# A change to a kernel

A Trainium2 kernel in raw Bass for eight cores. Each change is traced through the code before it is run; then its result is given, and at the end why.

## The inputs

From the reference program:

~~~python
kernel_name = 'mk_adj_preln_d2_adj_512_b2dbd4'
~~~

The reference program's inputs, by name, type and shape, before any split over the cores:

~~~text
x: float32 [64, 256, 512]
adj: float32 [256, 256]
L0_gnn_Wq: float32 [512, 512]
L0_gnn_bq: float32 [512]
L0_gnn_Wk: float32 [512, 512]
L0_gnn_bk: float32 [512]
L0_gnn_Wv: float32 [512, 512]
L0_gnn_bv: float32 [512]
L0_gnn_Wo: float32 [512, 512]
L0_gnn_bo: float32 [512]
L1_gnn_weight: float32 [512, 512]
L1_gnn_bias: float32 [512]
~~~

## The kernel

This version passes the check below. Parts that the changes do not touch are left out, as marked.

~~~python
from contextlib import ExitStack
import numpy as np
import concourse.bass as bass
from concourse import mybir
from concourse.bacc import Bacc
from concourse.bass_utils import run_bass_kernel_spmd
F32 = mybir.dt.float32
F32R = mybir.dt.float32r
ALU = mybir.AluOpType
ACT = mybir.ActivationFunctionType
P = 128
EPS = 1e-5
MASK = 1e9
HUGE = 3.0e38
def adjacency_layers(nc, x, adj, Wq, bq, Wk, bk, Wv, bv, Wo, bo, W1, b1, out):
    NB, N, D = x.shape
    H = 8
    HD = D // H
    NT = N // P
    DC = D // P
    PAIRS = H // 2
    LAST = NB * PAIRS - 1
    RING = 5
    SCALE = 1.0 / HD ** 0.5
    WARM, KEEP_WARM = 28, 4
    W1_STEP = 6
    assert HD * 2 == P and PAIRS == DC and NT == 2 and N * 2 == D and SCALE == 0.125 and NB >= 6
    FRONT, BACK, ALL_K = range(0, DC // 2), range(DC // 2, DC), range(DC)
    def product_of(g):
        i, c = divmod(g, PAIRS)
        early = {0: ("v0", 0, ALL_K), 1: ("v0", 1, ALL_K), 2: ("v", 1, FRONT), 3: ("v", 1, BACK),
                 4: ("wo", 0, FRONT), 5: ("wo", 0, BACK), 6: ("v", 2, FRONT), 7: ("v", 2, BACK),
                 8: ("wo", 1, FRONT), 9: ("wo", 1, BACK)}
        if g in early:
            return early[g]
        if i == NB - 1 and c >= 1:
            return [("wo", i - 1, FRONT), ("wo", i - 1, BACK), ("w1", i - 2, ALL_K)][c - 1]
        return [("v", i, ALL_K), ("wo", i - 1, ALL_K), ("y", i - 2, range(NT)), ("w1", i - 2, ALL_K)][c]
    def finished_in(g):
        kind, n, chunks = product_of(g)
        return (kind, n) if chunks[-1] == (NT if kind == "y" else DC) - 1 else None
    HALVES_OF_FRONTS = 2 * (sum(3 if n in (0, 1) else 1 for n in range(NB - 2)) + 2)
    BEFORE = {}
# ... lines 44 to 48 left out
    with ExitStack() as ctx:
        def sb(name, shape, dt=F32):
            return ctx.enter_context(nc.sbuf_tensor(name, shape, dt))
        def sem(name):
            return ctx.enter_context(nc.semaphore(name))
        def split_pair(name, shape):
            return sb(name + "_hi", shape, F32R), sb(name + "_lo", shape, F32R)
        wq, wk, wv, wo, w1 = (split_pair(n, [P, DC, D]) for n in ("wq", "wk", "wv", "wo", "w1"))
        adjT = split_pair("adjT", [P, NT, N])
        mask = sb("mask", [P, NT, N])
        obias = sb("obias", [P, D])
        ident = sb("ident", [P, P])
# ... lines 61 to 68 left out
        adjn = xr[:, RING - 1, 0, :].rearrange("p (t m) -> p t m", t=NT)
        h = sb("h", [P, NT, D])
        hT = split_pair("hT", [P, DC, N])
        K_HI, K_LO, Q_HI, Q_LO = range(4)
        qk = sb("qk", [P, 2, 4, N], F32R)
# ... lines 74 to 77 left out
        prob = sb("prob", [P, 2, NT, N])
        total = sb("total", [P, 2 * NT])
        rtotal = sb("rtotal", [P, 2 * NT])
        pT = split_pair("pT", [P, 2, NT, N])
# ... lines 82 to 88 left out
        def bank(name):
            return ctx.enter_context(nc.psum_tensor(name, [P, 512], F32))
        dense = [bank(f"dense{b}") for b in range(4)]
        score = [bank(f"score{e}") for e in range(2)]
        probT = [bank(f"probT{e}") for e in range(2)]
        def banks_of(kind, n):
            if kind in ("ht", "adj") or (kind, n) in (("wo", NB - 1), ("w1", NB - 1)):
                return score
            if kind == "qk":
                return probT if n == 1 else dense[0:2]
            if (kind, n) in (("y", NB - 3), ("w1", NB - 3), ("y", NB - 1)):
                return dense[0:2]
            return dense[2:4]
# ... lines 102 to 105 left out
        adj_loaded, bias_loaded, bo_loaded, b1_loaded = (sem(n) for n in ("adj_loaded", "bias_loaded", "bo_loaded", "b1_loaded"))
        WHOLE = slice(0, DC)
        COLS = [(WHOLE, slice(c * P, (c + 1) * P)) for c in range(PAIRS)]
        CHUNKS = [(slice(c, c + 1), slice(0, D)) for c in range(DC)]
        ROWS = [(slice(0, DC // 2), slice(0, D)), (slice(DC // 2, DC), slice(0, D))]
        x_stage = xr[:, 2:4, :, :].rearrange("p a b d -> p (a b) d")
        WEIGHTS = {
# ... lines 113 to 124 left out
        bias_turned, bias_cols_ready, bias_ready = sem("bias_turned"), sem("bias_cols_ready"), sem("bias_ready")
        def hT_of(n):
            if n != 1:
                return hT
            return tuple(w1[0][:, k * NT:(k + 1) * NT, :].rearrange("p a (b n) -> p (a b) n", n=N) for k in range(2))
        def yT_of(n):
            return hT if n == NB - 2 else yT
        KINDS = ("qk", "v0", "v", "wo", "ht", "adj", "w1", "y")
        filled = {k: sem(f"{k}_filled") for k in KINDS}
        hi_done = {k: sem(f"{k}_hi_done") for k in ("qk", "v0", "v", "ht", "adj", "y")}
        drained = {k: sem(f"{k}_drained") for k in KINDS}
        half_through = {k: sem(f"{k}_half_through") for k in KINDS + ("turn", "attend")}
        score_filled, logit_ready, exp_done = sem("score_filled"), sem("logit_ready"), sem("exp_done")
        rtotal_ready, prob_ready = sem("rtotal_ready"), sem("prob_ready")
        probT_filled, pT_hi_done, pT_ready = sem("probT_filled"), sem("pT_hi_done"), sem("pT_ready")
        attn_filled, orest_ready, omain_ready = sem("attn_filled"), sem("orest_ready"), sem("omain_ready")
        oT_hi_done, oT_ready = sem("oT_hi_done"), sem("oT_ready")
        stats1, mv1_ready, rs1_ready, h_ready, xc_ready = (sem(n) for n in ("stats1", "mv1_ready", "rs1_ready", "h_ready", "xc_ready"))
# ... lines 143 to 145 left out
        def f32(ap):
            return ap.bitcast(F32)
        def flat(ap):
            return ap.rearrange("p a b -> p (a b)")
        def half_of(e):
            return slice(e * HD, (e + 1) * HD)
        block = ctx.enter_context(nc.Block())
        WIDE = {("ht", 0), ("qk", 0), ("qk", 1), ("wo", NB - 1), ("w1", NB - 2), ("y", NB - 1), ("w1", NB - 1)}
        def count_of(n, part):
            return 2 * n + part + 1
        def v_count(i):
            return count_of(i - 1, 1)
        LAST_PIECES = [(0, slice(0, D), score[0][:, :]), (1, slice(0, N), score[1][:, 0:N]), (1, slice(N, D), probT[0][:, 0:N])]
        def filled_count(kind, n, part):
            if kind == "v":
                return v_count(n)
            return count_of(n, part) if (kind, n) in WIDE else count_of(n, 1)
        def chunks_of(part):
            return slice(2 * part, 2 * part + 2)
        @block.sync
        def _(sp):
            def load_x(b):
                sp.dma_start(xr[:, b % RING, :, :], x[b].rearrange("(t p) d -> p t d", p=P)).then_inc(x_loaded[b % RING], 16)
            def load_w(name, k):
                _, source, _, staged, pieces = WEIGHTS[name]
                rows, cols = pieces[k]
                sp.dma_start(staged[:, rows, cols], source.rearrange("(c p) n -> p c n", p=P)[:, rows, cols]).then_inc(w_loaded[name][k], 16)
            sp.dma_start(xr[:, 0, 0, :], x[0, 0:P, :]).then_inc(x0_first_loaded, 16)
            sp.dma_start(xr[:, 0, 1, :], x[0, P:N, :]).then_inc(x_loaded[0], 16)
            load_w("wq", 0)
            load_w("wk", 0)
            for n, b in enumerate((bq, bk, bv)):
                sp.dma_start(bias_rows[n * DC:(n + 1) * DC, :], b.rearrange("(c p) -> c p", p=P)).then_inc(bias_loaded, 16)
            load_w("wq", 1)
            load_w("wk", 1)
            sp.dma_start(adjn[:, :, :], adj.rearrange("(t p) m -> p t m", p=P)).then_inc(adj_loaded, 16)
            load_w("wq", 2)
            load_w("wk", 2)
            load_w("wv", 0)
            load_w("wv", 1)
            load_x(1)
            load_w("wq", 3)
            load_w("wk", 3)
            def load_w_after(name, before):
                for k in range(len(w_lo[before])):
                    sp.wait_ge(w_lo[before][k], 1)
                for k in range(DC):
                    load_w(name, k)
            def store_out(b):
                sp.wait_ge(drained["w1"], b * NT + NT)
                sp.dma_start(out[b].rearrange("(t p) d -> p t d", p=P), xr[:, b % RING, :, :]).then_inc(x_stored[b % RING], 16)
            load_w_after("wo", "wq")
            load_w_after("w1", "wk")
            for k in range(len(w_lo["wv"])):
                sp.wait_ge(w_lo["wv"][k], 1)
            load_x(2)
            load_x(3)
            for g in range(1, LAST):
                i, c = divmod(g, PAIRS)
                if g == 3:
                    sp.wait_ge(mask_ready, 1)
                    sp.wait_ge(filled["adj"], 2)
                    load_x(RING - 1)
                if c == 0 and i >= 3:
                    store_out(i - 3)
                if c == 0 and i >= 3 and i - 3 + RING < NB:
                    sp.wait_ge(x_stored[(i - 3) % RING], ((i - 3) // RING) * 16 + 16)
                    load_x(i - 3 + RING)
            for b in range(NB - 3, NB - 1):
                store_out(b)
            b = NB - 1
            for k, (t, columns, acc) in enumerate(LAST_PIECES):
                sp.wait_ge(drained["w1"], b * NT + k + 1)
                sp.dma_start(out[b, t * P:(t + 1) * P, columns], xr[:, b % RING, t, columns]).then_inc(last_stored, 16)
            for r in range(RING):
                sp.wait_ge(x_stored[r], 16 * len(range(r, NB - 1, RING)))
            sp.wait_ge(last_stored, len(LAST_PIECES) * 16)
# ... lines 223 to 230 left out
            def scales(mv, mv_ready, ve, var_ready, rs, rs_ready, n, tiles):
                own = slice(tiles[0], tiles[-1] + 1)
                pool.wait_ge(mv_ready, n * NT + tiles[-1] + 1)
                pool.tensor_tensor(ve[:, own], mv[:, own, 1], eps[:, own], ALU.add).then_inc(var_ready, len(tiles))
                pool.wait_ge(var_ready, n * NT + tiles[-1] + 1)
                pool.tensor_tensor(rs[:, own], ve[:, own], nhalf[:, own], ALU.pow).then_inc(rs_ready, len(tiles))
            def shifts(mv, rs, rs_ready, nm, nm_ready, n, tiles):
                pool.wait_ge(rs_ready, n * NT + tiles[-1] + 1)
                for t in tiles:
                    pool.tensor_scalar(nm[:, t:t + 1], mv[:, t, 0:1], rs[:, t:t + 1], -1.0, ALU.mult, ALU.mult).then_inc(nm_ready, 1)
            def weight_lo(name, k):
                w, _, _, staged, pieces = WEIGHTS[name]
                rows, cols = pieces[k]
                pool.wait_ge(w_hi[name][k], 1)
                pool.tensor_tensor(w[1][:, rows, cols], staged[:, rows, cols], f32(w[0][:, rows, cols]),
                                   ALU.subtract).then_inc(w_lo[name][k], 1)
            def oT_lo(g):
                pool.wait_ge(oT_hi_done, g + 1)
                c = g % PAIRS
                pool.tensor_tensor(oT[1][:, c, :], omain[:, :], f32(oT[0][:, c, :]), ALU.subtract).then_inc(oT_ready, 1)
            def add_bo(n):
                pool.wait_ge(h_ready, (n + 1) * NT)
                for t in range(NT):
                    pool.tensor_tensor(xr[:, n % RING, t, :], xr[:, n % RING, t, :], obias[:, :], ALU.add).then_inc(xc_ready, 1)
            def add_b1(n):
                pool.wait_ge(z_ready, (n + 1) * NT)
                for t in range(NT):
                    pool.tensor_tensor(xr[:, n % RING, t, :], xr[:, n % RING, t, :], b1bias, ALU.add).then_inc(xb_ready, 1)
            def h2_lo(n):
                pool.wait_ge(h2_hi_done, (n + 1) * NT)
                for t in range(NT):
                    pool.tensor_tensor(h2[1][:, t, :], z[:, t, :], f32(h2[0][:, t, :]), ALU.subtract).then_inc(h2_ready, 1)
# ... lines 263 to 317 left out
        def _(act):
            def weight_hi(name, k):
                w, _, scale, staged, pieces = WEIGHTS[name]
                rows, cols = pieces[k]
                act.wait_ge(w_loaded[name][k], 16)
                act.activation(w[0][:, rows, cols], staged[:, rows, cols], ACT.Copy, scale=scale).then_inc(w_hi[name][k], 1)
            def hi_of(kind, n, part):
                acc = banks_of(kind, n)[part]
                act.wait_ge(filled[kind], filled_count(kind, n, part))
                if kind == "qk":
                    c, ring = n % PAIRS, n % 2
                    if n >= 2:
                        act.wait_ge(score_filled, (n - 1) * 2)
                    bias = bias_cols[:, DC + c:DC + c + 1] if part == 1 else bqs[:, c:c + 1]
                    act.activation(qk[:, ring, K_HI if part == 1 else Q_HI, :], acc[:, 0:N], ACT.Identity,
                                   bias=bias).then_inc(hi_done[kind], 1)
                elif kind == "v0":
                    act.activation(v[:, 0, part, n * PAIRS:(n + 1) * PAIRS, 0, :], acc[:, 0:N].rearrange("p (h d) -> p h d", h=PAIRS),
                                   ACT.Copy).then_inc(hi_done[kind], 1)
                elif kind == "v":
                    act.activation(v[:, n % 2, part, :, 0, :], acc[:, :].rearrange("p (h d) -> p h d", h=H), ACT.Copy).then_inc(hi_done[kind], 1)
                elif kind == "ht":
                    act.activation(flat(hT_of(n)[0][:, chunks_of(part), :]), acc[:, :], ACT.Relu).then_inc(hi_done[kind], 1)
                elif kind == "adj":
                    act.activation(adjT[0][:, part, :], acc[:, 0:N], ACT.Copy).then_inc(hi_done[kind], 1)
                elif kind == "y":
                    act.activation(flat(yT_of(n)[0][:, chunks_of(part), :]), acc[:, :], ACT.Copy).then_inc(hi_done[kind], 1)
            def hi_of_both(kind, n):
                if kind in hi_done:
                    for part in range(2):
                        hi_of(kind, n, part)
            def pT_hi(g):
                act.wait_ge(probT_filled, (g + 1) * 2)
                for e in range(2):
                    act.activation(flat(pT[0][:, e, :, :]), probT[e][:, :], ACT.Copy).then_inc(pT_hi_done, 1)
            def orest_of(g):
                act.wait_ge(attn_filled, (g + 1) * 2)
                for e in range(2):
                    act.activation(orest[half_of(e), :], probT[e][HD:P, 0:N], ACT.Copy).then_inc(orest_ready, 1)
            def oT_hi(g):
                act.wait_ge(omain_ready, (g + 1) * 2)
                act.activation(oT[0][:, g % PAIRS, :], omain[:, :], ACT.Copy).then_inc(oT_hi_done, 1)
            def normalised(n, t):
                act.wait_ge(nm2_ready, n * NT + t + 1)
                act.activation(z[:, t, :], xr[:, n % RING, t, :], ACT.Relu, bias=nm2[:, t:t + 1], scale=rs2[:, t:t + 1]).then_inc(z_ready, 1)
            def h2_hi(n, t):
                act.wait_ge(z_ready, n * NT + t + 1)
                act.activation(h2[0][:, t, :], z[:, t, :], ACT.Relu).then_inc(h2_hi_done, 1)
            act.wait_ge(nm1_ready, 1)
            act.activation(h[:, 0, :], xr[:, 0, 0, :], ACT.Identity, bias=nm1[:, 0:1], scale=rs1[:, 0:1]).then_inc(h_first_ready, 1)
# ... lines 368 to 381 left out
            for g in range(LAST + 1):
# ... lines 383 to 385 left out
                if g >= 2:
                    if c == 2 and i >= 1:
                        if i == NB - 1:
                            act.wait_ge(half_through["wo"], HALVES_OF_FRONTS)
                        else:
                            act.wait_ge(filled["wo"], i * 2)
# ... lines 392 to 441 left out
        def _(dve):
            def lo(out_lo, acc, hi, inc, op0=ALU.add):
                return dve.scalar_tensor_tensor(out=out_lo, in0=acc, scalar=0.0, in1=hi, op0=op0,
                                                op1=ALU.subtract).then_inc(inc, 1)
            def weight_lo(name, k):
                w, _, scale, staged, pieces = WEIGHTS[name]
                rows, cols = pieces[k]
                dve.wait_ge(w_hi[name][k], 1)
                dve.scalar_tensor_tensor(out=w[1][:, rows, cols], in0=staged[:, rows, cols], scalar=scale,
                                         in1=f32(w[0][:, rows, cols]), op0=ALU.mult, op1=ALU.subtract).then_inc(w_lo[name][k], 1)
            def mean_variance(st, stats, mv, mv_ready, n, tiles):
                dve.wait_ge(stats, n * NT + tiles[-1] + 1)
                for t in tiles:
                    dve.bn_aggr(mv[:, t, :], st[:, t, :]).then_inc(mv_ready, 1)
            def statistics1(n):
                dve.wait_ge(x_loaded[n % RING], (n // RING) * 16 + 16)
                for t in range(NT):
                    dve.bn_stats(st1[:, t, :], xr[:, n % RING, t, :]).then_inc(stats1, 1)
            def statistics2(n):
                dve.wait_ge(drained["wo"], (n + 1) * 2)
                dve.wait_ge(z_ready, n * NT)
                for t in range(NT):
                    dve.bn_stats(st2[:, t, :], xr[:, n % RING, t, :]).then_inc(stats2, 1)
            def normalise(dst, src, mv, rs, rs_ready, done, n):
                dve.wait_ge(rs_ready, (n + 1) * NT)
                for t in range(NT):
                    dve.tensor_scalar(dst[:, t, :], src[:, t, :], mv[:, t, 0:1], rs[:, t:t + 1],
                                      ALU.subtract, ALU.mult).then_inc(done, 1)
            def drain(kind, n, part):
                acc = banks_of(kind, n)[part]
                if kind in hi_done:
                    dve.wait_ge(hi_done[kind], count_of(n - 1 if kind == "v" else n, part))
                else:
                    dve.wait_ge(filled[kind], filled_count(kind, n, part))
                if kind == "qk":
                    c, ring = n % PAIRS, n % 2
# ... lines 478 to 482 left out
                    heads = slice(n * PAIRS, (n + 1) * PAIRS)
                    lo(v[:, 0, part, heads, 1, :], acc[:, 0:N].rearrange("p (h d) -> p h d", h=PAIRS),
                       f32(v[:, 0, part, heads, 0, :]), drained[kind])
                elif kind == "v":
                    lo(v[:, n % 2, part, :, 1, :], acc[:, :].rearrange("p (h d) -> p h d", h=H),
                       f32(v[:, n % 2, part, :, 0, :]), drained[kind])
                elif kind == "ht":
                    lo(flat(hT_of(n)[1][:, chunks_of(part), :]), acc[:, :], flat(f32(hT_of(n)[0][:, chunks_of(part), :])), drained[kind], op0=ALU.max)
                elif kind == "adj":
                    lo(adjT[1][:, part, :], acc[:, 0:N], f32(adjT[0][:, part, :]), drained[kind])
                elif kind == "y":
                    lo(flat(yT_of(n)[1][:, chunks_of(part), :]), acc[:, :], flat(f32(yT_of(n)[0][:, chunks_of(part), :])), drained[kind])
                else:
                    dve.wait_ge({"wo": xc_ready, "w1": xb_ready}[kind], count_of(n, part))
                    dve.tensor_tensor(xr[:, n % RING, part, :], acc[:, :], xr[:, n % RING, part, :], ALU.add).then_inc(drained[kind], 1)
            def drain_both(kind, n):
                for part in range(2):
                    drain(kind, n, part)
            def row_sums(g, e):
                dve.wait_ge(exp_done, (g * 2 + e + 1) * NT)
                dve.reciprocal(rtotal[:, e * NT:(e + 1) * NT], total[:, e * NT:(e + 1) * NT]).then_inc(rtotal_ready, 1)
            def pT_lo(g, e):
                dve.wait_ge(pT_hi_done, g * 2 + e + 1)
                lo(flat(pT[1][:, e, :, :]), probT[e][:, :], flat(f32(pT[0][:, e, :, :])), pT_ready)
            def h2_lo(n, t):
                dve.wait_ge(h2_hi_done, n * NT + t + 1)
                lo(h2[1][:, t, :], z[:, t, :], f32(h2[0][:, t, :]), h2_ready, op0=ALU.max)
            def omain_of(g):
                c = g % PAIRS
                dve.wait_ge(orest_ready, (g + 1) * 2)
                if g >= 1:
                    dve.wait_ge(oT_ready, g)
                for e in range(2):
                    own = half_of(e)
                    dve.scalar_tensor_tensor(out=omain[own, :], in0=probT[e][0:HD, 0:N],
                                             scalar=bias_cols[own, 2 * DC + c:2 * DC + c + 1], in1=orest[own, :],
                                             op0=ALU.add, op1=ALU.add).then_inc(omain_ready, 1)
            dve.memset(f32(warm), 0.0).then_inc(warm_ready, 1)
            dve.wait_ge(x0_first_loaded, 16)
# ... lines 522 to 526 left out
            dve.wait_ge(rs1_ready, NT)
            dve.tensor_scalar(h[:, 1, :], xr[:, 0, 1, :], mv1[:, 1, 0:1], rs1[:, 1:2], ALU.subtract, ALU.mult).then_inc(h_ready, NT)
            weight_lo("wq", 0)
            drain("ht", 0, 0)
            drain("ht", 0, 1)
            weight_lo("wk", 0)
            dve.wait_ge(bias_turned, 1)
            dve.tensor_copy(bias_cols[:, :], probT[1][:, 0:3 * DC]).then_inc(bias_cols_ready, 1)
            dve.wait_ge(bias_cols_ready, 1)
            dve.tensor_scalar(bqs[:, :], bias_cols[:, 0:DC], -SCALE, None, ALU.mult).then_inc(bias_ready, 1)
            weight_lo("wq", 1)
            drain("qk", 0, 0)
            weight_lo("wk", 1)
            dve.wait_ge(adj_loaded, 16)
            dve.tensor_scalar(mask[:, :, :], adjn[:, :, :], 1.0, -MASK, ALU.subtract, ALU.mult).then_inc(mask_ready, 1)
            drain("qk", 0, 1)
            weight_lo("wq", 2)
            dve.wait_ge(mask_ready, 1)
            def logits(g, e):
                for t in range(NT):
                    k = e * NT + t
                    dve.tensor_tensor_reduce(
                        out=logit[:, e, t, :], in0=score[e][:, t * N:(t + 1) * N], in1=mask[:, t, :],
                        scale=1.0, scalar=HUGE, op0=ALU.add, op1=ALU.min,
                        accum_out=low[:, k:k + 1]).then_inc(logit_ready, 1)
# ... lines 552 to 622 left out
        def _(pe):
            SPLIT = ((0, 0), (0, 1), (1, 0))
            HIGH, LOW = ((0, 0), (1, 0)), ((0, 1),)
            def cols(k, width=P):
                return slice(k * width, (k + 1) * width)
            halves = dict.fromkeys(half_through, 0)
            def through(mm, kind):
                mm.then_inc(half_through[kind], 1)
                halves[kind] += 1
            def swap(kind):
                pe.wait_ge(half_through[kind], halves[kind])
            def weight_there(name, k):
                pe.wait_ge(w_hi[name][k], 1)
                pe.wait_ge(w_lo[name][k], 1)
            def wide(acc, stationary, moving, chunk, first, last):
                for n, (s, m) in enumerate(SPLIT):
                    mm = pe.matmul(acc, stationary[s][:, chunk[0], chunk[1]], moving[m][:, chunk[0], :],
                                   start=first and n == 0, stop=last and n == 2)
                return mm
            def qk_phase(n, phase, chunks):
                c = n % PAIRS
                accs = banks_of("qk", n)
                if phase == 0 and chunks[0] == 0:
                    if n < len(COLS):
                        weight_there("wq", n)
                        weight_there("wk", n)
                    if c == 0:
                        pe.wait_ge(drained["ht"], count_of(n // PAIRS, 1))
                    pe.wait_ge(drained["qk"], count_of(0 if n == 2 else n - 1, 1))
                if phase == 1 and chunks[0] == 0:
                    swap("qk")
                for k in chunks:
                    for s, m in SPLIT:
                        for side in range(2):
                            own, part = half_of(side), side ^ phase
                            mm = pe.matmul(accs[part][:, 0:N], (wq, wk)[part][s][own, k, cols(c)], hT_of(n // PAIRS)[m][own, k, :],
                                           start=(phase == 0 and k == 0 and (s, m) == SPLIT[0]), stop=(phase == 1 and k == DC - 1 and (s, m) == SPLIT[-1]))
                            if k == DC - 1 and (s, m) == SPLIT[-1]:
                                if phase == 1:
                                    mm.then_inc(filled["qk"], 1)
                                else:
                                    through(mm, "qk")
            def rows_phase(kind, n, phase, chunks, swapped=True):
                accs = banks_of(kind, n)
                front = chunks[0] == 0
                if phase == 0 and front:
                    if (kind, n) == ("y", NB - 3):
                        pe.wait_ge(drained["qk"], count_of(LAST, 1))
                    elif (kind, n) == ("w1", NB - 3):
                        pe.wait_ge(drained["y"], count_of(NB - 3, 1))
                    elif (kind, n) == ("wo", NB - 1):
                        pe.wait_ge(logit_ready, (LAST + 1) * 2 * NT)
                    elif (kind, n) == ("y", NB - 2):
                        pe.wait_ge(drained["wo"], count_of(NB - 2, 1))
                    else:
                        before, m = BEFORE[(kind, n)]
                        pe.wait_ge(drained[before], v_count(m) if before == "v" else count_of(m, 1))
                if kind == "y" and phase == 0:
                    if n == 0:
                        pe.wait_ge(drained["adj"], count_of(0, 1))
                    pe.wait_ge(h2_ready, count_of(n, 1))
                if phase == 1 and swapped or phase == 0 and not front:
                    swap(kind)
                last = phase == 1 and chunks[-1] == (NT if kind == "y" else DC) - 1
                for j in range(2 if kind == "y" else 1):
                    for k in chunks:
                        if phase == 0 and kind == "wo":
                            if n == 0:
                                weight_there("wo", k)
                            pe.wait_ge(oT_ready, n * PAIRS + k + 1)
                        if phase == 0 and kind == "w1":
                            if n == 0:
                                weight_there("w1", k)
                            if k % 2 == 0:
                                pe.wait_ge(drained["y"], count_of(n, k // 2))
                        for s, m in SPLIT:
                            for side in range(2):
                                own, part = half_of(side), side ^ phase
                                closes = k == chunks[-1] and (s, m) == SPLIT[-1] and j == (1 if kind == "y" else 0)
                                begins = phase == 0 and k == 0 and (s, m) == SPLIT[0]
                                if kind == "v":
                                    acc, stationary, moving = accs[part][:, :], hT_of(n)[s][own, k, cols(part)], wv[m][own, k, :]
                                elif kind == "wo":
                                    acc, stationary, moving = accs[part][:, :], oT[s][own, k, cols(part)], wo[m][own, k, :]
                                elif kind == "w1":
                                    acc, stationary, moving = accs[part][:, :], yT_of(n)[s][own, k, cols(part)], w1[m][own, k, :]
                                else:
                                    acc, stationary, moving = accs[part][:, cols(j, N)], h2[s][own, k, cols(2 * part + j)], adjT[m][own, k, :]
                                mm = pe.matmul(acc, stationary, moving, start=begins and j == 0, stop=closes and last, skip_group_check=(kind == "y"))
                                if closes and last:
                                    mm.then_inc(filled[kind], 1)
                                elif closes and (phase == 0 or chunks in (FRONT, BACK[0:1])):
                                    through(mm, kind)
            def v0_phase(half, phase, terms, chunks, begins=False, ends=False):
                accs = banks_of("v0", half)
                for k in chunks:
                    if half == 0 and phase == 0 and k % 2 == 0:
                        pe.wait_ge((w_lo if terms == LOW else w_hi)["wv"][k // 2], 1)
                    for s, m in terms:
                        for side in range(2):
                            own, part = half_of(side), side ^ phase
                            mm = pe.matmul(accs[part][:, 0:N], hT[s][own, k, cols(part)], wv[m][own, k, cols(half, N)],
                                           start=(begins and k == 0 and (s, m) == terms[0]), stop=(ends and k == DC - 1 and (s, m) == terms[-1]))
                            if k == DC - 1 and (s, m) == terms[-1]:
                                if ends:
                                    mm.then_inc(filled["v0"], 1)
                                else:
                                    through(mm, "v0")
            def adj_phase(phase):
                if phase == 0:
                    pe.wait_ge(adj_loaded, 16)
                    pe.wait_ge(logit_ready, 3 * 2 * NT)
                else:
                    swap("adj")
                for t in range(NT):
                    for side in range(2):
                        own, part = half_of(side), side ^ phase
                        mm = pe.transpose(score[part][:, t * P + side * HD:t * P + (side + 1) * HD],
                                          adjn[own, t, cols(part)], ident[own, own])
                        if t == NT - 1:
                            if phase == 1:
                                mm.then_inc(filled["adj"], 1)
                            else:
                                through(mm, "adj")
            def product_phase(g, phase):
                kind, n, chunks = product_of(g)
                if kind == "v0":
                    if phase == 0:
                        pe.wait_ge(drained["v0"], count_of(0, 1))
                    else:
                        swap("v0")
                    return v0_phase(n, phase, HIGH + LOW, chunks, begins=(phase == 0), ends=(phase == 1))
                rows_phase(kind, n, phase, chunks)
            def ht_phase(n, phase):
                if phase == 0:
                    pe.wait_ge(h_ready, (n + 1) * NT)
                    pe.wait_ge(logit_ready, ((n - 1) * PAIRS + 2) * 2 * NT)
                else:
                    swap("ht")
                for j in range(2):
                    for t in range(NT):
                        for side in range(2):
                            own, part = half_of(side), side ^ phase
                            mm = pe.transpose(score[part][:, j * N + t * P + side * HD:j * N + t * P + (side + 1) * HD],
                                              h[own, t, cols(2 * part + j)], ident[own, own])
                            if j == 1 and t == NT - 1:
                                if phase == 1:
                                    mm.then_inc(filled["ht"], 1)
                                else:
                                    through(mm, "ht")
            def turn_phase(g, phase):
                if phase == 0:
                    if g == 0:
                        pe.wait_ge(drained["qk"], count_of(1, 1))
                    else:
                        pe.wait_ge(omain_ready, g * 2)
                    pe.wait_ge(prob_ready, (g + 1) * 2)
                else:
                    swap("turn")
                for t in range(NT):
                    for m in range(NT):
                        for side in range(2):
                            own, e = half_of(side), side ^ phase
                            mm = pe.transpose(probT[e][:, m * N + t * P + side * HD:m * N + t * P + (side + 1) * HD],
                                              prob[own, e, t, cols(m)], ident[own, own])
                            if t == NT - 1 and m == NT - 1:
                                if phase == 1:
                                    mm.then_inc(probT_filled, 1)
                                else:
                                    through(mm, "turn")
            def scores(g):
                pe.wait_ge(drained["qk"], count_of(g, 1))
                if g >= 1:
                    pe.wait_ge(logit_ready, g * 2 * NT)
                if g % PAIRS == 2 and g // PAIRS + 1 < NB:
                    pe.wait_ge(drained["ht"], count_of(g // PAIRS + 1, 1))
                if g == 3:
                    pe.wait_ge(drained["adj"], count_of(0, 1))
                for t in range(NT):
                    for n, (q_part, k_part) in enumerate(((Q_HI, K_HI), (Q_HI, K_LO), (Q_LO, K_HI))):
                        for e in range(2):
                            own = half_of(e)
                            mm = pe.matmul(score[e][:, t * N:(t + 1) * N], qk[own, g % 2, q_part, cols(t)], qk[own, g % 2, k_part, :],
                                           start=(n == 0), stop=(n == 2))
                            if t == NT - 1 and n == 2:
                                mm.then_inc(score_filled, 1)
            def attend_phase(g, phase):
                i, c = divmod(g, PAIRS)
                if phase == 0:
                    if i == 0 and c % 2 == 0:
                        pe.wait_ge(drained["v0"], count_of(c // 2, 1))
                    elif c == 0:
                        pe.wait_ge(drained["v"], v_count(i))
                    pe.wait_ge(pT_ready, (g + 1) * 2)
                else:
                    swap("attend")
                for t in range(NT):
                    for n in range(2):
                        for side in range(2):
                            own, e = half_of(side), side ^ phase
                            mm = pe.matmul(probT[e][:, 0:N], v[own, i % 2, t, 2 * c + e, :, :].rearrange("p a d -> p (a d)"),
                                           pT[n][own, e, t, :], start=(phase == 0 and t == 0 and n == 0), stop=(phase == 1 and t == NT - 1 and n == 1))
                            if t == NT - 1 and n == 1:
                                if phase == 1:
                                    mm.then_inc(attn_filled, 1)
                                else:
                                    through(mm, "attend")
# ... lines 830 to 846 left out
            def second_qk():
                pe.wait_ge(bias_cols_ready, 1)
                for part, w in enumerate((wq, wk)):
                    weight_there(("wq", "wk")[part], 1)
                    for k in range(DC):
                        mm = wide(banks_of("qk", 1)[part][:, 0:N], w, hT, (k, cols(1)), k == 0, k == DC - 1)
                    mm.then_inc(filled["qk"], 1)
            pe.wait_ge(warm_ready, 1)
            for _ in range(WARM):
# ... lines 856 to 858 left out
            for t in range(NT):
                if t == 1:
                    pe.wait_ge(h_ready, NT)
                for part in range(2):
                    for j in range(2):
                        mm = pe.transpose(score[part][:, j * N + t * P:j * N + (t + 1) * P], h[:, t, cols(2 * part + j)], ident[:, :])
                    if t == NT - 1:
                        mm.then_inc(filled["ht"], 1)
            for _ in range(KEEP_WARM):
                pe.matmul(probT[0][:, 0:N], warm[:, 0:P], warm, start=True, stop=True)
# ... lines 869 to 878 left out
            v0_phase(0, 0, LOW, ALL_K)
            qk_phase(2, 1, ALL_K[3:4])
            swap("v0")
            v0_phase(0, 1, LOW, ALL_K, ends=True)
            for g in range(1, LAST - 1):
                i, c = divmod(g, PAIRS)
                turn_phase(g - 1, 0)
                scores(g)
                turn_phase(g - 1, 1)
                qk_phase(g + 2, 0, ALL_K)
                product_phase(g, 0)
                attend_phase(g - 1, 0)
                qk_phase(g + 2, 1, ALL_K[:1])
                attend_phase(g - 1, 1)
                if c == 1 and i + 1 < NB:
                    ht_phase(i + 1, 0)
                if g == 2:
                    adj_phase(0)
                qk_phase(g + 2, 1, ALL_K[1:])
                if c == 1 and i + 1 < NB:
                    ht_phase(i + 1, 1)
                if g == 2:
                    adj_phase(1)
                product_phase(g, 1)
            n = NB - 1
            g = LAST - 1
            turn_phase(g - 1, 0)
            scores(g)
            turn_phase(g - 1, 1)
            rows_phase("y", n - 2, 0, range(NT))
            rows_phase("wo", n - 1, 0, BACK)
            attend_phase(g - 1, 0)
            rows_phase("y", n - 2, 1, range(0, 1))
            attend_phase(g - 1, 1)
            rows_phase("y", n - 2, 1, range(1, NT), swapped=False)
            rows_phase("wo", n - 1, 1, BACK)
            g = LAST
            turn_phase(g - 1, 0)
            scores(g)
            turn_phase(g - 1, 1)
            rows_phase("w1", n - 2, 0, ALL_K)
            attend_phase(g - 1, 0)
            rows_phase("wo", n, 0, FRONT)
            attend_phase(g - 1, 1)
            rows_phase("wo", n, 1, FRONT)
            rows_phase("w1", n - 2, 1, ALL_K[0:1])
            turn_phase(g, 0)
            rows_phase("w1", n - 2, 1, ALL_K[1:2], swapped=False)
            turn_phase(g, 1)
            rows_phase("w1", n - 2, 1, ALL_K[2:3], swapped=False)
            rows_phase("wo", n, 0, BACK[0:1])
            attend_phase(g, 0)
            rows_phase("w1", n - 2, 1, ALL_K[3:4], swapped=False)
            attend_phase(g, 1)
            rows_phase("y", n - 1, 0, range(NT))
            rows_phase("wo", n, 1, BACK[0:1])
            rows_phase("y", n - 1, 1, range(NT))
            def last_w1(n, part, columns, acc):
                for half in (FRONT, BACK):
                    for s, terms in ((0, (0, 1)), (1, (0,))):
                        if part == 0:
                            pe.wait_ge((drained if s else hi_done)["y"], count_of(n, half[0] // 2))
                        for k in half:
                            for m in terms:
                                mm = pe.matmul(acc, yT_of(n)[s][:, k, cols(part)], w1[m][:, k, columns],
                                               start=(k == 0 and (s, m) == (0, 0)), stop=(s == 1 and k == DC - 1))
                mm.then_inc(filled["w1"], 1)
            pe.wait_ge(oT_ready, n * PAIRS + DC)
            for part in range(2):
                wide(score[part][:, :], oT, wo, (DC - 1, cols(part)), False, True).then_inc(filled["wo"], 1)
            for part, acc in enumerate(banks_of("w1", n - 1)):
                pe.wait_ge(drained["y"], count_of(n - 1, part))
                last_w1(n - 1, part, slice(0, D), acc[:, :])
            pe.wait_ge(drained["w1"], count_of(n - 2, 1))
            for t in range(NT):
                pe.wait_ge(h2_ready, count_of(n, t))
                for part in range(2):
                    for j in range(2):
# ... lines 957 to 959 left out
                    if t == NT - 1:
                        mm.then_inc(filled["y"], 1)
            pe.wait_ge(drained["wo"], count_of(n, 1))
            pe.wait_ge(omain_ready, (LAST + 1) * 2)
            for part, columns, acc in LAST_PIECES:
                last_w1(n, part, columns, acc)
CORES = 8
SHARED = ["adj", "L0_gnn_Wq", "L0_gnn_bq", "L0_gnn_Wk", "L0_gnn_bk", "L0_gnn_Wv", "L0_gnn_bv",
          "L0_gnn_Wo", "L0_gnn_bo", "L1_gnn_weight", "L1_gnn_bias"]
def kernel(**inputs):
# ... lines 970 to 974 left out
    args = [nc.dram_tensor("x", x_shape, F32, kind="ExternalInput").ap()]
    args += [nc.dram_tensor(name, a.shape, F32, kind="ExternalInput").ap() for name, a in shared.items()]
    args.append(nc.dram_tensor("out", x_shape, F32, kind="ExternalOutput").ap())
# ... lines 978 to 982 left out
~~~

## The check

Each version is built for the chip and then run in the instruction-level simulator with its race detector on. The run must end, and the outputs must be finite and agree with the reference within bounds. A version can fail by a data race, a semaphore race, a deadlock, NaN or inf, wrong values, a read of memory that it has not written, or a refusal by the build. The simulator fills memory that was never written with NaN and refuses most reads of bytes that still belong to an earlier tile. The race detector takes semaphore waits and drains, with what follows from them, as order. Queue order serves between TensorE's matmuls and transposes, except in the row-tile case below; on another engine it does not order a compute instruction's write after an earlier compute instruction's read, whatever the distance. It also counts as data races, when nothing orders them, two engines on one PSUM bank and 32-partition quadrant, reads included; two matmuls from different row tiles of one tiling mode into one bank and quadrant; and two Pool instructions in which different Q7 cores both read or both write the same 16 partitions, the cores being counted from each operand's start partition. A wait on an engine's compute instruction covers its earlier compute instructions. Most reads of SBUF or PSUM bytes last written under another tensor's name are refused, padding included.

## Change 1, to the kernel above

~~~diff
--- before.py
+++ after.py
@@ -133,7 +133,7 @@
         filled = {k: sem(f"{k}_filled") for k in KINDS}
         hi_done = {k: sem(f"{k}_hi_done") for k in ("qk", "v0", "v", "ht", "adj", "y")}
         drained = {k: sem(f"{k}_drained") for k in KINDS}
-        half_through = {k: sem(f"{k}_half_through") for k in KINDS + ("turn", "attend")}
+        half_through = {k: sem(f"{k}_half_through") for k in KINDS + ("attend",)}
         score_filled, logit_ready, exp_done = sem("score_filled"), sem("logit_ready"), sem("exp_done")
         rtotal_ready, prob_ready = sem("rtotal_ready"), sem("prob_ready")
         probT_filled, pT_hi_done, pT_ready = sem("probT_filled"), sem("pT_hi_done"), sem("pT_ready")
@@ -162,6 +162,12 @@
             return count_of(n, part) if (kind, n) in WIDE else count_of(n, 1)
         def chunks_of(part):
             return slice(2 * part, 2 * part + 2)
+        def tokens_from(tile, side):
+            return tile.rearrange("p k (t r j) -> p k t r j", r=2, j=HD)[:, :, :, side, :]
+        def turned(acc):
+            return acc.rearrange("p (k t j) -> p k t j", t=NT, j=HD)
+        def key_chunks(tile):
+            return tile.rearrange("p e m n -> p (e m) n")
         @block.sync
         def _(sp):
             def load_x(b):
@@ -336,10 +342,12 @@
                                    ACT.Copy).then_inc(hi_done[kind], 1)
                 elif kind == "v":
                     act.activation(v[:, n % 2, part, :, 0, :], acc[:, :].rearrange("p (h d) -> p h d", h=H), ACT.Copy).then_inc(hi_done[kind], 1)
+                elif kind == "ht" and n == 0:
+                    act.activation(flat(hT[0][:, chunks_of(part), :]), acc[:, :], ACT.Relu).then_inc(hi_done[kind], 1)
                 elif kind == "ht":
-                    act.activation(flat(hT_of(n)[0][:, chunks_of(part), :]), acc[:, :], ACT.Relu).then_inc(hi_done[kind], 1)
+                    act.activation(tokens_from(hT_of(n)[0], part), turned(acc[:, :]), ACT.Relu).then_inc(hi_done[kind], 1)
                 elif kind == "adj":
-                    act.activation(adjT[0][:, part, :], acc[:, 0:N], ACT.Copy).then_inc(hi_done[kind], 1)
+                    act.activation(tokens_from(adjT[0], part), turned(acc[:, 0:N]), ACT.Copy).then_inc(hi_done[kind], 1)
                 elif kind == "y":
                     act.activation(flat(yT_of(n)[0][:, chunks_of(part), :]), acc[:, :], ACT.Copy).then_inc(hi_done[kind], 1)
             def hi_of_both(kind, n):
@@ -348,8 +356,8 @@
                         hi_of(kind, n, part)
             def pT_hi(g):
                 act.wait_ge(probT_filled, (g + 1) * 2)
-                for e in range(2):
-                    act.activation(flat(pT[0][:, e, :, :]), probT[e][:, :], ACT.Copy).then_inc(pT_hi_done, 1)
+                for side in range(2):
+                    act.activation(tokens_from(key_chunks(pT[0]), side), turned(probT[side][:, :]), ACT.Copy).then_inc(pT_hi_done, 1)
             def orest_of(g):
                 act.wait_ge(attn_filled, (g + 1) * 2)
                 for e in range(2):
@@ -486,10 +494,12 @@
                 elif kind == "v":
                     lo(v[:, n % 2, part, :, 1, :], acc[:, :].rearrange("p (h d) -> p h d", h=H),
                        f32(v[:, n % 2, part, :, 0, :]), drained[kind])
+                elif kind == "ht" and n == 0:
+                    lo(flat(hT[1][:, chunks_of(part), :]), acc[:, :], flat(f32(hT[0][:, chunks_of(part), :])), drained[kind], op0=ALU.max)
                 elif kind == "ht":
-                    lo(flat(hT_of(n)[1][:, chunks_of(part), :]), acc[:, :], flat(f32(hT_of(n)[0][:, chunks_of(part), :])), drained[kind], op0=ALU.max)
+                    lo(tokens_from(hT_of(n)[1], part), turned(acc[:, :]), f32(tokens_from(hT_of(n)[0], part)), drained[kind], op0=ALU.max)
                 elif kind == "adj":
-                    lo(adjT[1][:, part, :], acc[:, 0:N], f32(adjT[0][:, part, :]), drained[kind])
+                    lo(tokens_from(adjT[1], part), turned(acc[:, 0:N]), f32(tokens_from(adjT[0], part)), drained[kind])
                 elif kind == "y":
                     lo(flat(yT_of(n)[1][:, chunks_of(part), :]), acc[:, :], flat(f32(yT_of(n)[0][:, chunks_of(part), :])), drained[kind])
                 else:
@@ -501,9 +511,9 @@
             def row_sums(g, e):
                 dve.wait_ge(exp_done, (g * 2 + e + 1) * NT)
                 dve.reciprocal(rtotal[:, e * NT:(e + 1) * NT], total[:, e * NT:(e + 1) * NT]).then_inc(rtotal_ready, 1)
-            def pT_lo(g, e):
-                dve.wait_ge(pT_hi_done, g * 2 + e + 1)
-                lo(flat(pT[1][:, e, :, :]), probT[e][:, :], flat(f32(pT[0][:, e, :, :])), pT_ready)
+            def pT_lo(g, side):
+                dve.wait_ge(pT_hi_done, g * 2 + side + 1)
+                lo(tokens_from(key_chunks(pT[1]), side), turned(probT[side][:, :]), f32(tokens_from(key_chunks(pT[0]), side)), pT_ready)
             def h2_lo(n, t):
                 dve.wait_ge(h2_hi_done, n * NT + t + 1)
                 lo(h2[1][:, t, :], z[:, t, :], f32(h2[0][:, t, :]), h2_ready, op0=ALU.max)
@@ -728,22 +738,16 @@
                                     mm.then_inc(filled["v0"], 1)
                                 else:
                                     through(mm, "v0")
-            def adj_phase(phase):
-                if phase == 0:
-                    pe.wait_ge(adj_loaded, 16)
-                    pe.wait_ge(logit_ready, 3 * 2 * NT)
-                else:
-                    swap("adj")
-                for t in range(NT):
-                    for side in range(2):
-                        own, part = half_of(side), side ^ phase
-                        mm = pe.transpose(score[part][:, t * P + side * HD:t * P + (side + 1) * HD],
-                                          adjn[own, t, cols(part)], ident[own, own])
-                        if t == NT - 1:
-                            if phase == 1:
+            def turn_adj():
+                pe.wait_ge(adj_loaded, 16)
+                pe.wait_ge(logit_ready, 3 * 2 * NT)
+                for m in range(NT):
+                    for t in range(NT):
+                        for side in range(2):
+                            own = half_of(side)
+                            mm = pe.transpose(score[side][:, m * P + t * HD:m * P + (t + 1) * HD], adjn[own, t, cols(m)], ident[own, own])
+                            if m == NT - 1 and t == NT - 1:
                                 mm.then_inc(filled["adj"], 1)
-                            else:
-                                through(mm, "adj")
             def product_phase(g, phase):
                 kind, n, chunks = product_of(g)
                 if kind == "v0":
@@ -753,43 +757,30 @@
                         swap("v0")
                     return v0_phase(n, phase, HIGH + LOW, chunks, begins=(phase == 0), ends=(phase == 1))
                 rows_phase(kind, n, phase, chunks)
-            def ht_phase(n, phase):
-                if phase == 0:
-                    pe.wait_ge(h_ready, (n + 1) * NT)
-                    pe.wait_ge(logit_ready, ((n - 1) * PAIRS + 2) * 2 * NT)
-                else:
-                    swap("ht")
-                for j in range(2):
+            def turn_h(n):
+                pe.wait_ge(h_ready, (n + 1) * NT)
+                pe.wait_ge(logit_ready, ((n - 1) * PAIRS + 2) * 2 * NT)
+                for k in ALL_K:
                     for t in range(NT):
                         for side in range(2):
-                            own, part = half_of(side), side ^ phase
-                            mm = pe.transpose(score[part][:, j * N + t * P + side * HD:j * N + t * P + (side + 1) * HD],
-                                              h[own, t, cols(2 * part + j)], ident[own, own])
-                            if j == 1 and t == NT - 1:
-                                if phase == 1:
-                                    mm.then_inc(filled["ht"], 1)
-                                else:
-                                    through(mm, "ht")
-            def turn_phase(g, phase):
-                if phase == 0:
-                    if g == 0:
-                        pe.wait_ge(drained["qk"], count_of(1, 1))
-                    else:
-                        pe.wait_ge(omain_ready, g * 2)
-                    pe.wait_ge(prob_ready, (g + 1) * 2)
+                            own = half_of(side)
+                            mm = pe.transpose(score[side][:, k * P + t * HD:k * P + (t + 1) * HD], h[own, t, cols(k)], ident[own, own])
+                            if k == DC - 1 and t == NT - 1:
+                                mm.then_inc(filled["ht"], 1)
+            def turn(g):
+                if g == 0:
+                    pe.wait_ge(drained["qk"], count_of(1, 1))
                 else:
-                    swap("turn")
-                for t in range(NT):
+                    pe.wait_ge(omain_ready, g * 2)
+                pe.wait_ge(prob_ready, (g + 1) * 2)
+                for e in range(2):
                     for m in range(NT):
-                        for side in range(2):
-                            own, e = half_of(side), side ^ phase
-                            mm = pe.transpose(probT[e][:, m * N + t * P + side * HD:m * N + t * P + (side + 1) * HD],
-                                              prob[own, e, t, cols(m)], ident[own, own])
-                            if t == NT - 1 and m == NT - 1:
-                                if phase == 1:
+                        for t in range(NT):
+                            for side in range(2):
+                                own, k = half_of(side), e * NT + m
+                                mm = pe.transpose(probT[side][:, k * P + t * HD:k * P + (t + 1) * HD], prob[own, e, t, cols(m)], ident[own, own])
+                                if e == 1 and m == NT - 1 and t == NT - 1:
                                     mm.then_inc(probT_filled, 1)
-                                else:
-                                    through(mm, "turn")
             def scores(g):
                 pe.wait_ge(drained["qk"], count_of(g, 1))
                 if g >= 1:
@@ -882,29 +873,23 @@
             v0_phase(0, 1, LOW, ALL_K, ends=True)
             for g in range(1, LAST - 1):
                 i, c = divmod(g, PAIRS)
-                turn_phase(g - 1, 0)
+                turn(g - 1)
                 scores(g)
-                turn_phase(g - 1, 1)
                 qk_phase(g + 2, 0, ALL_K)
                 product_phase(g, 0)
                 attend_phase(g - 1, 0)
                 qk_phase(g + 2, 1, ALL_K[:1])
                 attend_phase(g - 1, 1)
                 if c == 1 and i + 1 < NB:
-                    ht_phase(i + 1, 0)
+                    turn_h(i + 1)
                 if g == 2:
-                    adj_phase(0)
+                    turn_adj()
                 qk_phase(g + 2, 1, ALL_K[1:])
-                if c == 1 and i + 1 < NB:
-                    ht_phase(i + 1, 1)
-                if g == 2:
-                    adj_phase(1)
                 product_phase(g, 1)
             n = NB - 1
             g = LAST - 1
-            turn_phase(g - 1, 0)
+            turn(g - 1)
             scores(g)
-            turn_phase(g - 1, 1)
             rows_phase("y", n - 2, 0, range(NT))
             rows_phase("wo", n - 1, 0, BACK)
             attend_phase(g - 1, 0)
@@ -913,18 +898,16 @@
             rows_phase("y", n - 2, 1, range(1, NT), swapped=False)
             rows_phase("wo", n - 1, 1, BACK)
             g = LAST
-            turn_phase(g - 1, 0)
+            turn(g - 1)
             scores(g)
-            turn_phase(g - 1, 1)
             rows_phase("w1", n - 2, 0, ALL_K)
             attend_phase(g - 1, 0)
             rows_phase("wo", n, 0, FRONT)
             attend_phase(g - 1, 1)
             rows_phase("wo", n, 1, FRONT)
             rows_phase("w1", n - 2, 1, ALL_K[0:1])
-            turn_phase(g, 0)
+            turn(g)
             rows_phase("w1", n - 2, 1, ALL_K[1:2], swapped=False)
-            turn_phase(g, 1)
             rows_phase("w1", n - 2, 1, ALL_K[2:3], swapped=False)
             rows_phase("wo", n, 0, BACK[0:1])
             attend_phase(g, 0)
~~~

### Trace

1. Hunks in order.
- `half_through` loses the key "turn".
- New views: `tokens_from` (picks tokens t*128 + side*64 + j), `turned` (bank columns as k, t, j) and `key_chunks` (pT as 4 chunks).
- `hi_of`: "ht" splits into n == 0 (old layout) and n >= 1 (new); "adj" takes the new layout.
- `pT_hi`: loops over side, not head.
- `drain`: the same three changes on DVE; `pT_lo` likewise.
- `adj_phase` becomes `turn_adj` (score banks, `filled["adj"]`).
- `ht_phase` becomes `turn_h` (score banks, `filled["ht"]`).
- `turn_phase` becomes `turn` (probT banks, `probT_filled`).
- Main loop and tail: one call at the place of the old phase 0; the phase 1 calls go.

2. Does the "turn" key have other users? The printed users were `through(mm, "turn")` and `swap("turn")`, both deleted. `halves` is built from the dict, so it shrinks too. "ht" and "adj" stay in KINDS as idle semaphores. No printed line breaks.

3. Layout of `turn_h(n)`. It writes `score[side][:, k*P + t*HD : k*P + (t+1)*HD]` from `h[own, t, cols(k)]`.
- First: k=0, t=0, side=0 gives score[0] columns 0..63, holding tokens 0..63 of feature chunk 0.
- Middle: k=2, t=1, side=1 gives score[1] columns 320..383, holding tokens 192..255 of chunk 2.
- Last: k=3, t=1, side=1 gives columns 448..511.

Both banks are filled, all 512 columns. `turned` reads 512 as k=4, t=2, j=64. `tokens_from(hT, 1)` at k=2, t=1 gives tokens 128+64+j = 192..255. The values land where qk and v read them.

4. hT of image 1 is a view of `w1[0]`: `"p a (b n) -> p (a b) n"` gives strides 512 and 256, merging to 4 chunks of 256. It splits again as t stride 128, r stride 64, j stride 1. Legal. Image 0 is still filled by 128-row transposes into `score[part]` at `j*N + t*P`, and the n == 0 branch keeps the old reading. Consistent.

5. Layout of `turn_adj`. score[side] columns m*128 + t*64 + j hold adj[t*128+side*64+j, m*128+p]. `tokens_from(adjT[0], part)` has k=2, t=2, j=64, matching `acc[:, 0:N]` at 256 columns. The old code put adj[t*128+side*64+j, part*128+p] at adjT[p, part, token], so the values are the same.

6. Layout of `turn`. With k = e*2+m, probT[side] columns k*128 + t*64 + j go to pT chunk (e m), token t*128+side*64+j. Example e=1, m=0, t=1, side=0: k=2, columns 320..383, tokens 128..191 of pT[:, 1, 0]. `attend_phase` reads `pT[n][own, e, t, :]` only after `pT_ready` reaches (g+1)*2, hence after both sides. This matters because each side now fills half of both heads. It holds.

7. Operands. Each changed DVE `lo` has one PSUM input and one SBUF input, with free dims k, t, j: three at most, and k/t merge on the SBUF side. PSUM is only read, as fp32. `f32` on the strided view keeps the element size. All start at partition 0. Every innermost run is 64 elements, inside its row.

8. Row tiles and banks. Do two row tiles meet in one bank? In `turn`, rows 0..63 write only probT[0] and rows 64..127 only probT[1]; likewise for score. That is why no swap is needed inside. What wrote the bank before?
- probT: `attend_phase(g-1, 1)` with sides swapped, but `turn(g)` waits for `omain_ready` g*2, which follows `attn_filled`. For g = 0, `drained["qk"]` 4 covers it.
- score: `scores` sends half e into score[e], the same assignment as `turn_h`, and `logit_ready` is awaited: n=1 waits 8, n=3 waits 40, n=5 waits 72. `turn_adj` waits 12.
- After: `scores(g+1)` waits for `drained["ht"]` when its c is 2; `scores(3)` waits for `drained["adj"]`.

ACT and DVE: the DVE drain of a bank waits for that bank's own hi (`g*2 + side + 1`, `count_of(n, part)`). No bank is shared in time.

9. Counts. Each new function increments twice per call, once on each side's last transpose. `filled_count("ht", n)` is 2n+2 for n >= 1; after image 0's two, `turn_h(1)` brings 4. `probT_filled` after turn(g) is 2g+2. "adj" reaches 2, which load_x(4) also awaits before overwriting adjn. All agree.

10. Earlier increments: what did the old late phase 1 cover that is now uncovered? `probT_filled` once came after `scores(g)`. The qk ring is guarded by its own `score_filled` (n-1)*2, so that loss closes there.

11. `filled["ht"]` once came after `qk_phase(g + 2, 1, ALL_K[1:])`, and now comes before it. At g=9 (i=2, c=1), `turn_h(3)` fills score, then qk(11) still reads `hT_of(2)`, which is hT. ACT's `hi_of("ht", 3, ...)` writes hT too, waiting itself only for `filled["ht"]` 8. Is the write ordered after qk(11)'s reads? If ACT calls `hi_of("qk", 11, ...)` first, its wait for `filled["qk"]` 24 covers those matmuls, which complete in program order by the Trainium skill's page on TensorE. If the call falls in ACT's c == 2 trip after `act.wait_ge(filled["wo"], i * 2)`, the product that ends PE's c == 1 trip covers them as well. Only ht before qk in the same trip would race. The ACT order is in lines left out. In the passing code qk was filled before ht, so qk first is the natural service order; that supports it without proving it.

12. Same question for other images: ht(1) writes the w1 view, and image 0's qk reads hT, so disjoint. ht(2) at g=5 writes hT while qk(7) reads the w1 view; disjoint, and hT(0)'s readers ended at the g=1 product. Reuse of the w1 view by the real w1 weights is guarded in lines left out. Images 4 to 7 repeat the case of step 11. For i >= 1, `v` of image i reads `hT_of(i)` at c=0 or earlier, before `turn_h(i+1)`.

13. Deadlock. The removed phases waited only on PE's own half counts. The new functions carry the same outside waits at the old phase 0 places. In the tail, `turn(LAST)` waits for omain of LAST-1, whose attend phase 1 was issued earlier, and `prob_ready`, fed by `scores(LAST)`, issued earlier. No cycle appears.

14. WAR on pT: `pT_hi(g)` follows turn(g), which follows attend(g-1) on PE, and the count 2g+2 proves completion. On prob and h, the fill counts come from the last transposes that read them.

15. Weighing. Layout, counts, banks and waits agree. The riskiest access is ACT's write of hT for image 3 beside qk(11); within the printed lines, the `filled["qk"]` wait in `hi_of` closes it if qk is served first. Should it fail, a data race on hT is the likeliest form. The forecast is a pass.

Verdict before the run: it passes the check (chance of passing: 73 in 100).

### Result

The version failed with a data race.

~~~text
RaceCondition: Single-core race (core 0)
WRITE(hT_hi) without proper synchronization with prior op READ(hT_hi) which is PE instruction #1296, but this WRITE is only synchronized with PE instructions through #1291.
Prior Instruction I-3934 :  PE Matmult out=[dt.float32@dense1_set:[[512, 128], [1, 256]]] in=[dt.float32r@hT_hi_set+256:[[1024, 64], [1, 256]], dt.float32r@wk_lo_set+896:[[2048, 64], [1, 128]]] start_tensor_calc=False stop_tensor_calc=False tile_size=(64, 128) tile_position=(0, 0) 
Current Instruction I-822 : ACT Activation wait:S[ht_filled]>=8 out=[dt.float32r@hT_hi_set:[[1024, 128], [128, 8], [1, 64]]] in=[dt.float32@score0_set:[[512, 128], [1, 512]], 0, 1, 0] func=ActivationFunctionType.Relu  update:S[ht_hi_done]++1
~~~

## Trying a fix

Step 11 found this: `S[ht_filled]>=8` guards ACT's write from `score[0]` for image 3, while PE #1296 is qk(11), k=1, `wk_lo`, reading `hT_hi` after `turn_h(3)`. #1291 precedes that read. `turn_h`'s fill must again follow `qk_phase(g + 2, 1, ALL_K[1:])`.

~~~diff
--- before.py
+++ after.py
@@ -881,9 +881,9 @@
                 qk_phase(g + 2, 1, ALL_K[:1])
                 attend_phase(g - 1, 1)
+                qk_phase(g + 2, 1, ALL_K[1:])
                 if c == 1 and i + 1 < NB:
                     turn_h(i + 1)
                 if g == 2:
                     turn_adj()
-                qk_phase(g + 2, 1, ALL_K[1:])
                 product_phase(g, 1)
             n = NB - 1
~~~

Both `filled["ht"]` increments now follow the last qk read of hT, and `filled["adj"]` follows qk(4), as before the change. The qk phase writes dense banks and needs nothing from either turn, so no cycle or bank clash arises, and all counts stay. The remaining risk is a second fault hidden by the first, in left-out lines that relied on the later `probT_filled`; the printed guards on pT and the qk ring make that unlikely. Chance of passing: 86 in 100.

The patched version passed the check.

The run confirms that the fault is cured: each `filled["ht"]` increment now follows the last reads of `hT` by `qk_phase(g + 2, 1, ALL_K[1:])`. The patched version was not run on a chip. The new one-pass turns stay; only their place before those matmuls is given up. The race reported is on no buffer of `turn_adj()`, so the need of its move is unproven.

## Why change 1 failed

The rule is stated in the check: a wait on an engine's compute instruction covers its earlier compute instructions, and so not its later ones. In the passing kernel `ht_phase(i + 1, 1)`, which increments `filled["ht"]`, followed the last matmuls of `qk_phase`, so that one wait protected `hT`.

A chip could be harmed too. The Trainium skill's architecture page says that engines run in parallel and that unsynchronised access to one memory is a real hazard, so ACT could replace image 2's activations while PE still reads them. Not run on a chip.

The trace in hindsight. Step 11 found the exact pair and then let it go. It took "qk first is the natural service order" as support, with only PE's old fill order and no printed line of ACT's order behind it, and step 15 built the pass on that.

The printed code argues the other way. `scores(10)` waits for `drained["ht"]` of image 3, while qk(11) is not awaited until `qk_phase(12, 0, ALL_K)` and `scores(11)`, both later on PE. So ht is the more urgent of the two.

Step 10 asked what the late increment of `probT_filled` had covered; the same question about `filled["ht"]` deserved a finding. Step 12 says rightly that ht(1) and ht(2) meet no such read. The DVE write of `hT_lo` behind `hi_done["ht"]` likely raced as well; no message names it, and the patched version orders it through the same fill.

To carry over. When a change moves the matmul or transpose that carries a semaphore increment earlier on TensorE, list the reads and writes that now follow it. For each buffer or bank that they share with the waiter, or with work ordered only through it, find a wait that still orders the two where one of them writes. A likely service order on the other engine is no such wait.
